# A change to a kernel

A Trainium2 kernel in raw Bass. Each change is traced through the code before it is run; then its result is given, and at the end why.

## The inputs

From the reference program:

~~~python
kernel_name = 'mk_perceiver_d1_seqx_r2_e5a53f'
~~~

The reference program's inputs, by name, type and shape:

~~~text
x: float32 [4, 128, 512]
ctx_1024: float32 [4, 2048, 512]
mask_BxS2_bf1: bool [4, 2048]
L0_xattn_Wq: float32 [512, 512]
L0_xattn_Wk: float32 [512, 512]
L0_xattn_Wv: float32 [512, 512]
L0_xattn_Wo: float32 [512, 512]
L0_xattn_bo: float32 [512]
L0_xattn_g1: float32 [512]
L0_xattn_b1: float32 [512]
L0_xattn_g2: float32 [512]
L0_xattn_b2: float32 [512]
L0_attn_Wq: float32 [512, 512]
L0_attn_bq: float32 [512]
L0_attn_Wk: float32 [512, 512]
L0_attn_bk: float32 [512]
L0_attn_Wv: float32 [512, 512]
L0_attn_bv: float32 [512]
L0_attn_Wo: float32 [512, 512]
L0_attn_bo: float32 [512]
L0_ffn_ln_gamma: float32 [512]
L0_ffn_ln_beta: float32 [512]
L0_ffn_gate_w: float32 [8, 512]
L0_ffn_w1: float32 [8, 1024, 512]
L0_ffn_w2: float32 [8, 512, 1024]
~~~

## The kernel

This version passes the check below. Parts that the changes do not touch are left out, as marked.

~~~python
from contextlib import ExitStack
import numpy as np
import concourse.bass as bass
from concourse import mybir
F32, F16, U8 = mybir.dt.float32, mybir.dt.float16, mybir.dt.uint8
ALU, ACT, AX = mybir.AluOpType, mybir.ActivationFunctionType, mybir.AxisListType
P = 128
NB = 4
D = 512
NC = D // P
TOK = NB * P
KEYS = 2048
NKT = KEYS // P
HEADS, HD = 16, 32
HPG = P // HD
NG = HEADS // HPG
NPAIR = NKT // 2
# ... lines 18 to 28 left out
KB = 512
NKB = KEYS // KB
# ... lines 31 to 33 left out
def attention_steps():
    def scores(g, p):
        return [("s", g, p, 0), ("s", g, p, 1)]
    steps = []
    for kt in range(2, 8):
        n = RAW // 2 + kt - 2
        if n > 2:
            steps.append(("ln", n))
        steps += [("t", 2 * n), ("t", 2 * n + 1)] + [("v", kt, c) for c in range(NC)]
    assert 2 * n + 1 == NKT - 1
    steps += [("k", 0, kb) for kb in range(NKB)] + [("v", kt, c) for kt in (8, 9) for c in range(NC)]
    steps += [("k", 1, 0), ("next ln", 0), ("next ln", 1)] + [("k", 1, kb) for kb in (1, 2, 3)]
    steps += [("next load", 0), ("next load", 1)]
    p1 = [[("p1", g, j, kb) for h in range(2) for j in range(HPG) for kb in (2 * h, 2 * h + 1)] for g in range(NG)]
    for kt in range(10, 14):
        for c in range(NC):
            steps += [("v", kt, c), p1[0].pop(0)]
    steps += [("v", 14, c) for c in range(NC)] + [("mt", 0)] + [("v", 15, c) for c in (0, 1)]
    steps += scores(0, 0) + scores(0, 1) + [("v", 15, c) for c in (2, 3)]
    for g in range(NG):
        for p in range(NPAIR):
            if (g, p) == (NG - 1, NPAIR - 1):
                steps.append(("presum", g))
# ... lines 57 to 60 left out
            if (g, p) == (2, NPAIR - 1):
                steps += tiles + work[:1] + [("mt", 3)] + work[1:]
                continue
            for n in range(5):
                steps += work[n:n + 1] + tiles[n:n + 1]
            if g < 2 and p >= NPAIR - 3:
                steps.append(("k", g + 2, p - NPAIR + 3))
            if p == 1 and g:
                steps.append(("den", g - 1))
        if g < NG - 1:
            steps.append(("sums", g))
        if g < 2:
            steps += [("mt", g + 1), ("k", g + 2, 3)] + scores(g + 1, 0) + scores(g + 1, 1)
        if g == 2:
            steps += scores(3, 0) + scores(3, 1)
    assert not any(p1)
    return steps + [("next t", 0), ("next t", 1), ("sums", NG - 1), ("next t", 2), ("next t", 3)] + \
# ... lines 78 to 80 left out
def maxima_first(steps):
    order = list(steps)
    for step in [step for step in steps if step[0] == "k" and step[1] > 1]:
# ... lines 84 to 90 left out
def last_steps():
    steps = []
    for step in attention_steps():
        if not step[0].startswith("next "):
            steps.append(step)
        if step in SPLITS:
            n = 2 * SPLITS.index(step)
            steps += [("spl", n), ("spl", n + 1)]
        if step == ("av", 2, 1, 1):
            steps.append(("xln",))
    return steps
# ... lines 102 to 115 left out
def cross_attention(nc, io, t, s):
    in_loop, at_end = attention_steps(), last_steps()
    ring = [("v", kt) for kt in AHEAD_V]
    ring += [step[:2] if step[0] == "v" else step for step in in_loop
             if step[0] in ("k", "mt") or (step[0] == "v" and step[2] == 0) or (step[0] == "p1" and step[1] > 0)]
    assert len(ring) % 2 == 0
    PER_BATCH = {"v": NKT, "k": NG * NKB, "p1": NG * HPG * NKB, "mt": NG}
# ... lines 123 to 125 left out
    with ExitStack() as ctx:
        def sb(name, shape, dt=F32):
            return ctx.enter_context(nc.sbuf_tensor(name, shape, dt))
        def sem(name):
            return ctx.enter_context(nc.semaphore(name))
# ... lines 131 to 143 left out
        vals = sb("vals", [P, NKT, D])
        k_f = sb("k_f", [P, 2, KB])
        k_hi = [sb(f"k_hi{h}", [P, 2 * KB], F16) for h in range(2)]
        k_lo = [sb(f"k_lo{h}", [P, 2 * KB], F16) for h in range(2)]
        mpart = sb("mpart", [P, HPG, NKB])
        mgroup = sb("mgroup", [P, 2, HPG])
        pT = sb("pT", [P, PT, 2 * KB])
        acc_pool, acc_dve, acc = sb("acc_pool", [P, 2 * KB]), sb("acc_dve", [P, 2 * KB]), sb("acc", [P, KB])
# ... lines 152 to 158 left out
        mask_ones, mask_neg = t.k_stack[0][0:NB, 2, :], t.k_stack[0][0:NB, 3, :]
        q_f = k_f
        bo_bc = acc
        ps_s = [ctx.enter_context(nc.psum_tensor(f"ps_s{i}", [P, 2 * KB], F32)) for i in range(2)]
        ps_r = [ctx.enter_context(nc.psum_tensor(f"ps_r{i}", [P, KB], F32)) for i in range(2)]
        ps_o = [ctx.enter_context(nc.psum_tensor(f"ps_o{i}", [P, KB], F32)) for i in range(2)]
        raw_in = [sem(f"raw_in{i}") for i in range(RAW)]
        stat_dve, var_dve, normed = sem("c_stat"), sem("c_var"), sem("c_normed")
        pool_pow = sem("c_pow")
        tr, tr_hi, tr_lo = sem("c_tr"), sem("c_tr_hi"), sem("c_tr_lo")
        v_mm, v_out = sem("v_mm"), sem("v_out")
        k_mm, k_f_out, k_hi_out, k_lo_out = sem("k_mm"), sem("k_f_out"), sem("k_hi_out"), sem("k_lo_out")
        k_in = [[sem(f"k_in{u}{h}") for h in range(2)] for u in range(2)]
        mask_in = sem("c_mask_in")
        p1_mm, p1_max, m_max, mt_mm, m_row = (sem("p1_mm"), sem("p1_max"), sem("m_max"), sem("mt_mm"),
                                                        sem("m_row"))
        s_mm, exp_done, av_mm = sem("s_mm"), sem("exp_done"), sem("av_mm")
        pool_add, dve_first, dve_second, dve_third, sums_done = (sem("pool_add"), sem("dve_first"), sem("dve_second"),
                                                                 sem("dve_third"), sem("sums_done"))
        den_mm, rden_done, norm_out, fin = sem("den_mm"), sem("rden_done"), sem("norm_out"), sem("fin")
        op_mm, x_done = sem("op_mm"), sem("x_done")
        self_in = [sem(f"self_in{i}") for i in range(4)]
        def p1_bank(step, n):
            if step[1] == 0:
                return ps_s[n % 2][:, KB * (n // 2 % 2):KB * (n // 2 % 2 + 1)]
            return ps_r[ring_place(step) % 2][:, :]
        split_hi, split_lo = sem("split_hi"), sem("split_lo")
        x_in, w_in, vec_in, bo_in = sem("x_in"), [sem(f"w_in{i}") for i in range(4)], sem("vec_in"), sem("bo_in")
        const = sem("const")
        x_st, x_var, x_pow, x_normed = sem("x_st"), sem("x_var"), sem("x_pow"), sem("x_normed")
        gains_done, w_hi, w_lo = sem("gains_done"), sem("w_hi"), sem("w_lo")
        x_tr, x_tr_hi, x_tr_lo = sem("x_tr"), sem("x_tr_hi"), sem("x_tr_lo")
        bias_mm, bias_out = sem("bias_mm"), sem("bias_out")
        q_mm, q_out, q_hi_s, q_lo_s = sem("q_mm"), sem("q_out"), sem("q_hi_s"), sem("q_lo_s")
        mask_u8_in, mask_done, mask_rows_out, placed = (sem("mask_u8_in"), sem("mask_done"), sem("mask_rows_out"),
                                                        sem("placed"))
        folded = [(0, w_raw[0], wq_hi, wq_lo), (2, w_raw[2], t.wv_hi, t.wv_lo), (3, w_raw[0], wo_hi, wo_lo),
                  (1, w_raw[1], t.wk_hi, t.wk_lo)]
        PLACED = 16 * 3 * HPG
        CONSTS = 5
        def self_weight(n, half):
            i, c = n // NC, n % NC
            if half == "raw":
# ... lines 202 to 208 stand in the diff
            def load(b, kt):
                sp.dma_start(raw[:, kt % RAW, :],
                             io.context[bass.ds(b * NKT + kt, 1), :, :].rearrange("o p c -> (o p) c")
                             ).then_inc(raw_in[kt % RAW], 16)
            def reload(step, b):
                for kt in (2 * step[1], 2 * step[1] + 1):
                    sp.wait_ge(normed, b * NKT + kt + 1)
                    load(b, kt + RAW)
            sp.dma_start(t.x[:, :, :], io.x.rearrange("b t c -> t b c")).then_inc(x_in, 16)
            sp.dma_start(vectors[:, :, :], io.vectors).then_inc(vec_in, 16)
            sp.dma_start(t.ident[:, :], io.ident).then_inc(x_in, 16)
            sp.dma_start(w_raw[0], chunked(io.wqT)).then_inc(w_in[0], 16)
            for kt in range(RAW):
                load(0, kt)
            sp.dma_start(w_raw[2], chunked(io.wvT)).then_inc(w_in[2], 16)
            sp.dma_start(w_raw[1], chunked(io.wkT)).then_inc(w_in[1], 16)
            sp.dma_start(mask_u8[:, :], io.mask).then_inc(mask_u8_in, 16)
            sp.dma_start(bo_bc[:, :], io.xbo.partition_broadcast(P)).then_inc(bo_in, 16)
            sp.wait_ge(w_lo, 1)
            sp.wait_ge(bias_mm, 1)
            sp.dma_start(w_raw[0], chunked(io.woT)).then_inc(w_in[3], 16)
            for n in AHEAD_LN:
                reload(("ln", n), 0)
            sp.wait_ge(mask_done, 1)
            sp.wait_ge(const, CONSTS)
            sp.dma_start(io.mask_rows[:, 0, :], mask_ones).then_inc(mask_rows_out, 16)
            sp.dma_start(io.mask_rows[:, 1, :], mask_neg).then_inc(mask_rows_out, 16)
            for part_sem, k, part in ((q_hi_s, 0, q_hi), (q_hi_s, 2, q_hi), (q_lo_s, 1, q_lo)):
                sp.wait_ge(part_sem, NG)
                for j in range(HPG):
                    heads = t.q_stack[HD * k:HD * (k + 1), :, :].rearrange("p (g j) n -> p j g n", j=HPG)
                    sp.dma_start(heads[:, j, :, :], part[HD * j:HD * (j + 1), :, :]).then_inc(placed, 16)
            reload(("ln", 2), 0)
            def self_weight_in(i):
                sp.dma_start((raw, xn)[i % 2][:, :, :], chunked((io.a_wqT, io.a_wkT, io.a_wvT, io.a_woT)[i])
                             ).then_inc(self_in[i], 16)
            def one_batch(b, steps):
                for step in steps:
                    step, bb = of_batch(step, b)
                    if step[0] == "load" or (step[0] == "ln" and (bb is b or step[1] > AHEAD_LN[-1])):
                        if steps is in_loop or step[1] + RAW // 2 < NKT // 2:
                            reload(step, bb)
                    if step[0] == "k" and step[2] % 2 == 1:
# ... lines 252 to 254 left out
                        if (g, h) == (0, 0) and steps is at_end:
                            sp.wait_ge(tr, NB * NKT)
# ... lines 257 to 265 left out
                        for j in range(HPG):
                            for k, part in enumerate((k_hi[h], k_hi[h], k_lo[h])):
                                sp.dma_start(t.k_stack[u][HD * k:HD * (k + 1), j, 2 * KB * h:2 * KB * (h + 1)],
                                             part[HD * j:HD * (j + 1), :]).then_inc(k_in[u][h], 16)
            with sp.Fori(0, NB - 1) as b:
                one_batch(b, in_loop)
# ... lines 272 to 276 left out
        def _(pool):
            def deviations(n, b):
                two = slice(2 * (n % 2), 2 * (n % 2) + 2)
                pool.wait_ge(var_dve, b * (NKT // 2) + n + 1)
                for k, (x, y, op) in enumerate(((mv[:, two, 1], t.eps[:, 0:2], ALU.add),
# ... lines 282 to 284 left out
                    pool.wait_ge(pool_pow, (b * (NKT // 2) + n) * 3 + k + 1)
# ... lines 286 to 305 left out
            def one_batch(b, steps):
                n_add = 0
                for step in steps:
                    step, bb = of_batch(step, b)
                    if step[0] == "ln":
                        deviations(step[1], bb)
                    if step[0] == "xln":
                        self_deviations(nc, pool, t, s, 0)
                    if step == ("presum", NG - 1) or (step[0] == "sums" and step[1] < NG - 1):
                        g = step[1]
                        if g:
                            pool.wait_ge(dve_second, b * NG + g)
                        for p in range(1, POOL_ADDS[g] + 1):
                            pool.wait_ge(exp_done, b * NG * NPAIR + NPAIR * g + p + 1)
                            nc.gpsimd.tensor_tensor(acc_pool[:, :], pT[:, 0, :] if p == 1 else acc_pool[:, :],
                                                    pT[:, p % PT, :], ALU.add).then_inc(pool_add, 1)
                            n_add += 1
                            pool.wait_ge(pool_add, b * sum(POOL_ADDS) + n_add)
            with pool.Fori(0, NB - 1) as b:
                one_batch(b, in_loop)
            one_batch(NB - 1, at_end)
        @block.vector
        def _(v):
            def statistics(kt, b):
                v.wait_ge(raw_in[kt % RAW], (b * (NKT // RAW) + kt // RAW + 1) * 16)
                nc.vector.bn_stats(stats[:, kt % 4, :], raw[:, kt % RAW, :]).then_inc(stat_dve, 1)
            def variances(n, b):
                v.wait_ge(stat_dve, b * NKT + 2 * n + 2)
                nc.vector.memset(carrier[:, :], 0.0)
                for kt in (2 * n, 2 * n + 1):
                    last = nc.vector.bn_aggr(mv[:, kt % 4, :], stats[:, kt % 4, :])
                last.then_inc(var_dve, 1)
            def normalise(n, b):
                v.wait_ge(pool_pow, (b * (NKT // 2) + n + 1) * 3)
                for kt in (2 * n, 2 * n + 1):
                    if kt >= RAW:
                        v.wait_ge(tr, b * NKT + kt - RAW + 1)
                    nc.vector.tensor_scalar(xn[:, kt % RAW, :], raw[:, kt % RAW, :], mv[:, kt % 4, 0:1],
                                            rstd[:, kt % 4:kt % 4 + 1], ALU.subtract,
                                            ALU.mult).then_inc(normed, 1)
            def low_half(kt, b):
                if 2 <= kt < NKT - 2 and kt % 2 == 0:
                    statistics(kt + 2, b)
                    statistics(kt + 3, b)
# ... lines 350 to 356 stand in the diff
                    statistics(2 * n, b)
                    statistics(2 * n + 1, b)
                    variances(n, b)
                for n in AHEAD_LN:
                    normalise(n, b)
            def low_weight(n):
                i, w, hi, lo = folded[n]
                v.wait_ge(w_hi, n + 1)
                for c in range(NC):
                    last = nc.vector.scalar_tensor_tensor(out=lo[:, c, :], in0=w[:, c, :],
                                                          scalar=gains[:, i, c:c + 1] if i < 3 else W_SCALE,
                                                          in1=hi[:, c, :], op0=ALU.mult, op1=ALU.subtract)
                last.then_inc(w_lo, 1)
            v.wait_ge(x_in, 32)
            for k, src in enumerate((t.x, hat)):
                for b in range(NB):
                    nc.vector.bn_stats(x_stats[:, b, :], src[:, b, :]).then_inc(x_st, 1)
                v.wait_ge(x_st, NB * (k + 1))
                for b in range(NB):
                    last = nc.vector.bn_aggr(x_mv[:, k, b, :], x_stats[:, b, :])
                last.then_inc(x_var, 1)
                if k == 0:
                    v.wait_ge(vec_in, 16)
                    for i in range(3):
                        nc.vector.tensor_scalar(gains[:, i, :], vectors[:, min(i, 1), :], W_SCALE, None,
                                                ALU.mult).then_inc(gains_done, 1)
                v.wait_ge(x_var, k + 1)
                v.wait_ge(x_pow, 2 * k + 2)
                for b in range(NB):
                    nc.vector.tensor_scalar(hat[:, b, :], src[:, b, :], x_mv[:, k, b, 0:1],
                                            x_rstd[:, k, b:b + 1], ALU.subtract, ALU.mult).then_inc(x_normed, 1)
                v.wait_ge(x_normed, NB * (k + 1))
            v.wait_ge(gains_done, 3)
            low_weight(0)
            for b in range(NB):
                v.wait_ge(x_tr_hi, b + 1)
                nc.vector.tensor_tensor(xT_lo[:, :, P * b:P * (b + 1)],
                                        ps_s[b % 2][:, KB:2 * KB].rearrange("p (c n) -> p c n", c=NC),
                                        xT_hi[:, :, P * b:P * (b + 1)], ALU.subtract).then_inc(x_tr_lo, 1)
            first_tiles(0)
            v.wait_ge(mask_u8_in, 16)
            nc.vector.tensor_scalar(mask_neg, mask_u8[:, :], 1.0, -MASKED, ALU.subtract, ALU.mult).then_inc(mask_done, 1)
            low_weight(1)
# ... lines 400 to 412 left out
            def one_batch(b, steps):
                n_p1 = 0
                for step in maxima_first(steps):
# ... lines 416 to 424 left out
                    elif kind == "k":
                        g, kb = step[1:]
                        n = NKB * g + kb
                        h, half = kb // 2, slice(KB * (kb % 2), KB * (kb % 2 + 1))
                        v.wait_ge(k_hi_out, b * NG * NKB + n + 1)
                        nc.vector.tensor_tensor(k_lo[h][:, half], k_f[:, kb % 2, :], k_hi[h][:, half],
# ... lines 431 to 442 left out
                    elif kind in ("presum", "sums"):
# ... lines 444 to 458 left out
                        nc.vector.tensor_tensor(acc_dve[:, :], acc_dve[:, :], acc_pool[:, :],
                                                ALU.add).then_inc(dve_second, 1)
                        v.wait_ge(dve_second, b * NG + g + 1)
                        if g:
                            v.wait_ge(den_mm, b * NG + g)
                        nc.vector.tensor_tensor(acc[:, :], acc_dve[:, 0:KB], acc_dve[:, KB:2 * KB],
                                                ALU.add).then_inc(sums_done, 1)
                    elif kind == "den":
                        g = step[1]
                        v.wait_ge(den_mm, b * NG + g + 1)
                        nc.vector.reciprocal(rden[:, :], ps_o[g % 2][:, P:2 * P]).then_inc(rden_done, 1)
                        v.wait_ge(rden_done, b * NG + g + 1)
                        nc.vector.tensor_tensor(oT[:, g, :], ps_o[g % 2][:, 0:P], rden[:, :],
                                                ALU.mult).then_inc(norm_out, 1)
                        v.wait_ge(norm_out, b * NG + g + 1)
                        nc.vector.tensor_scalar(oT[:, g, :], oT[:, g, :], vbias[:, g:g + 1], A_SCALE,
                                                ALU.add, ALU.mult).then_inc(fin, 1)
                        v.wait_ge(split_hi, b * NG + g + 1)
                        nc.vector.tensor_tensor(oT_lo[:, g, :], oT[:, g, :], oT_hi[:, g, :],
                                                ALU.subtract).then_inc(split_lo, 1)
                    elif kind == "op":
                        v.wait_ge(op_mm, b + 1)
                        here = t.x[:, bass.ds(b, 1), :].rearrange("p o c -> p (o c)")
                        nc.vector.scalar_tensor_tensor(out=here, in0=ps_s[0][:, KB:2 * KB], scalar=UNSCALE, in1=here,
                                                       op0=ALU.mult, op1=ALU.add).then_inc(x_done, 1)
                    elif kind == "xln":
                        for b_ in range(NB - 1):
                            nc.vector.bn_stats(t.a_stats[:, b_, :], t.x[:, b_, :]).then_inc(s.a_st, 1)
                        v.wait_ge(s.a_st, NB - 1)
                        for b_ in range(NB - 1):
                            last = nc.vector.bn_aggr(t.a_mv[:, b_, :], t.a_stats[:, b_, :])
                        last.then_inc(s.a_var, 1)
                    elif kind == "spl":
                        n = step[1]
                        v.wait_ge(s.self_hi, n + 1)
                        nc.vector.scalar_tensor_tensor(out=self_weight(n, "lo"), in0=self_weight(n, "raw"),
                                                       scalar=W_SCALE, in1=self_weight(n, "hi"), op0=ALU.mult,
                                                       op1=ALU.subtract).then_inc(s.self_lo, 1)
            with v.Fori(0, NB - 1) as b:
                one_batch(b, in_loop)
            one_batch(NB - 1, at_end)
        @block.scalar
        def _(act):
# ... lines 502 to 508 stand in the diff
                nc.scalar.activation(vals[:, kt, :], ps_r[ring_place(("v", kt)) % 2][:, :], ACT.Copy,
                                     scale=UNSCALE).then_inc(v_out, 1)
            def high_weight(n):
                i, w, hi, lo = folded[n]
                act.wait_ge(w_in[i], 16)
                for c in range(NC):
                    last = nc.scalar.activation(hi[:, c, :], w[:, c, :], ACT.Copy,
                                                scale=gains[:, i, c:c + 1] if i < 3 else W_SCALE)
                last.then_inc(w_hi, 1)
            def bias_columns_out(i, n):
                act.wait_ge(bias_mm, n)
                bank, at = bias_bank(i)
                nc.scalar.activation((qbias, kbias, vbias)[i][:, :], bank[:, at:at + NG], ACT.Copy).then_inc(bias_out, 1)
                act.wait_ge(bias_out, n)
            act.wait_ge(gains_done, 3)
            high_weight(0)
            for b in range(NB):
                act.wait_ge(x_tr, b + 1)
                nc.scalar.activation(xT_hi[:, :, P * b:P * (b + 1)],
                                     ps_s[b % 2][:, KB:2 * KB].rearrange("p (c n) -> p c n", c=NC),
                                     ACT.Copy).then_inc(x_tr_hi, 1)
            high_weight(1)
            bias_columns_out(0, 1)
            high_weight(2)
            for g in range(NG):
                act.wait_ge(q_mm, g + 1)
                if g >= 2:
                    act.wait_ge(q_lo_s, g - 1)
                nc.scalar.activation(q_f[:, g % 2, :], ps_o[g % 2][:, :], ACT.Identity, bias=qbias[:, g:g + 1],
                                     scale=UNSCALE).then_inc(q_out, 1)
                act.wait_ge(q_out, g + 1)
                nc.scalar.activation(q_hi[:, g, :], q_f[:, g % 2, :], ACT.Copy).then_inc(q_hi_s, 1)
            for kt in AHEAD_T:
                high_half(kt, 0)
            bias_columns_out(2, 2)
            high_weight(3)
            for kt in AHEAD_V:
                values_out(kt, 0)
            bias_columns_out(1, 3)
            def one_batch(b, steps):
                def exp(g, p):
                    n = NPAIR * g + p
                    act.wait_ge(s_mm, b * NG * NPAIR + n + 1)
# ... lines 552 to 559 left out
                    nc.scalar.activation(pT[:, p % PT, :], ps_s[p % 2][:, :], ACT.Exp,
                                         scale=SM_SCALE).then_inc(exp_done, 1)
                for step in steps:
                    step, bb = of_batch(step, b)
                    kind = step[0]
                    if kind == "t":
                        high_half(step[1], bb)
                    elif kind == "v" and step[2] == NC - 1:
                        values_out(step[1], bb)
                    elif kind == "k":
                        g, kb = step[1:]
                        n = NKB * g + kb
                        h, half = kb // 2, slice(KB * (kb % 2), KB * (kb % 2 + 1))
                        act.wait_ge(k_mm, b * NG * NKB + n + 1)
                        if n >= 2:
                            act.wait_ge(k_lo_out, b * NG * NKB + n - 1)
                        nc.scalar.activation(k_f[:, kb % 2, :], ps_r[ring_place(step) % 2][:, :], ACT.Identity,
                                             bias=kbias[:, g:g + 1], scale=UNSCALE).then_inc(k_f_out, 1)
                        act.wait_ge(k_f_out, b * NG * NKB + n + 1)
                        if g:
                            act.wait_ge(k_in[(g - 1) % 2][h], (b * 2 + (g - 1) // 2 + 1) * KIN)
                        nc.scalar.activation(k_hi[h][:, half], k_f[:, kb % 2, :], ACT.Copy).then_inc(k_hi_out, 1)
                    elif kind == "mt":
                        g = step[1]
                        act.wait_ge(mt_mm, b * NG + g + 1)
                        nc.scalar.activation(
                            t.q_stack[SHIFT_ROW:SHIFT_ROW + 1, HPG * g:HPG * (g + 1), bass.ds(b * P, P)],
                            ps_r[ring_place(step) % 2][SHIFT_ROW:SHIFT_ROW + 1, :].rearrange("o (j n) -> o j n", j=HPG),
                            ACT.Copy, scale=-1.0).then_inc(m_row, 1)
                    elif kind == "s" and step[3] == 1:
                        exp(*step[1:3])
                    elif kind == "den":
                        g = step[1]
                        act.wait_ge(fin, b * NG + g + 1)
                        nc.scalar.activation(oT_hi[:, g, :], oT[:, g, :], ACT.Copy).then_inc(split_hi, 1)
                    elif kind == "spl":
                        n = step[1]
                        act.wait_ge(self_in[n // NC], 16)
                        nc.scalar.activation(self_weight(n, "hi"), self_weight(n, "raw"), ACT.Copy,
                                             scale=W_SCALE).then_inc(s.self_hi, 1)
            with act.Fori(0, NB - 1) as b:
                one_batch(b, in_loop)
            one_batch(NB - 1, at_end)
        @block.tensor
# ... lines 604 to 613 stand in the diff
            def ring_bank(step, b):
                n = ring_place(step)
                kind = ring[n - 2][0]
                if n >= 2:
                    before = sum(r[0] == kind for r in ring[:n - 1]) + (HPG * NKB if kind == "p1" else 0)
                    pe.wait_ge(released[kind], b * PER_BATCH[kind] + before)
                return ps_r[n % 2]
            def values_quarter(kt, c, b):
                if c == 0:
                    ring_bank(("v", kt), b)
                    pe.wait_ge(tr_lo, b * NKT + kt + 1)
                bank, keys = ps_r[ring_place(("v", kt)) % 2], slice(P * kt, P * (kt + 1))
                nc.tensor.matmul(bank[:, :], cT_hi[:, c, keys], t.wv_hi[:, c, :], start=(c == 0), stop=False)
                nc.tensor.matmul(bank[:, :], cT_hi[:, c, keys], t.wv_lo[:, c, :], start=False, stop=False)
                last = nc.tensor.matmul(bank[:, :], cT_lo[:, c, keys], t.wv_hi[:, c, :], start=False,
                                        stop=(c == NC - 1))
                if c == NC - 1:
                    last.then_inc(v_mm, 1)
            def bias_columns(i):
                pe.wait_ge(w_in[i], 16)
                bank, at = bias_bank(i)
                for g in range(NG):
                    for c in range(NC):
                        last = nc.tensor.matmul(bank[:, at + g:at + g + 1],
                                                w_raw[i][:, c, P * g:P * (g + 1)],
                                                vectors[:, 2 + min(i, 1), c:c + 1], start=(c == 0), stop=(c == NC - 1))
                last.then_inc(bias_mm, 1)
            pe.wait_ge(vec_in, 16)
            bias_columns(0)
            pe.wait_ge(x_in, 32)
            for b in range(NB):
                pe.wait_ge(x_normed, NB + b + 1)
                if b >= 2:
                    pe.wait_ge(x_tr_lo, b - 1)
                for c in range(NC):
                    last = nc.tensor.transpose(ps_s[b % 2][:, KB + P * c:KB + P * (c + 1)], hat[:, b, P * c:P * (c + 1)],
                                               t.ident[:, :])
                last.then_inc(x_tr, 1)
            pe.wait_ge(w_lo, 1)
            pe.wait_ge(x_tr_lo, NB)
            for g in range(NG):
                if g >= 2:
                    pe.wait_ge(q_out, g - 1)
                col = slice(P * g, P * (g + 1))
                for c in range(NC):
                    nc.tensor.matmul(ps_o[g % 2][:, :], wq_hi[:, c, col], xT_hi[:, c, :], start=(c == 0), stop=False)
                    nc.tensor.matmul(ps_o[g % 2][:, :], wq_hi[:, c, col], xT_lo[:, c, :], start=False, stop=False)
                    last = nc.tensor.matmul(ps_o[g % 2][:, :], wq_lo[:, c, col], xT_hi[:, c, :], start=False,
                                            stop=(c == NC - 1))
                last.then_inc(q_mm, 1)
            for kt in AHEAD_T:
                transposes(kt, 0)
            bias_columns(2)
            pe.wait_ge(w_lo, 2)
            for kt in AHEAD_V:
                if kt == 1:
# ... lines 670 to 675 stand in the diff
                for step in steps:
                    step, bb = of_batch(step, b)
                    kind = step[0]
                    if kind == "t":
                        transposes(step[1], bb)
                    elif kind == "v":
                        kt, c = step[1:]
                        values_quarter(kt, c, bb)
                    elif kind == "k":
                        g, kb = step[1:]
                        bank = ring_bank(step, b)
                        if kb == 0:
                            pe.wait_ge(tr_lo, b * NKT + NKT)
                            pe.wait_ge(w_lo, 4)
                        col, keys = slice(P * g, P * (g + 1)), slice(KB * kb, KB * (kb + 1))
                        for c in range(NC):
                            nc.tensor.matmul(bank[:, :], t.wk_hi[:, c, col], cT_hi[:, c, keys], start=(c == 0), stop=False)
                            nc.tensor.matmul(bank[:, :], t.wk_hi[:, c, col], cT_lo[:, c, keys], start=False, stop=False)
                            last = nc.tensor.matmul(bank[:, :], t.wk_lo[:, c, col], cT_hi[:, c, keys], start=False,
                                                    stop=(c == NC - 1))
                        last.then_inc(k_mm, 1)
                    elif kind == "p1":
                        g, j, kb = step[1:]
                        if g:
                            ring_bank(step, b)
                        elif n_p1 >= 4:
                            pe.wait_ge(p1_max, b * PER_BATCH["p1"] + n_p1 - 3)
                        bank = p1_bank(step, n_p1)
                        n_p1 += 1
                        if (g, j, kb) == (0, 0, 0):
                            pe.wait_ge(mask_in, (b + 1) * 16 * 2)
                            pe.wait_ge(placed, PLACED)
                            pe.wait_ge(const, CONSTS + 2)
                        if j == 0 and kb % 2 == 0:
                            pe.wait_ge(k_in[g % 2][kb // 2], (b * 2 + g // 2 + 1) * KIN)
                        nc.tensor.matmul(bank, t.q_stack[0:ROWS, HPG * g + j, bass.ds(b * P, P)],
                                         t.k_stack[g % 2][0:ROWS, j, KB * kb:KB * (kb + 1)],
                                         start=True, stop=True).then_inc(p1_mm, 1)
                    elif kind == "mt":
                        g = step[1]
                        bank = ring_bank(step, b)
                        pe.wait_ge(m_max, b * NG + g + 1)
                        for j in range(HPG):
                            last = nc.tensor.matmul(bank[SHIFT_ROW:SHIFT_ROW + 1, P * j:P * (j + 1)],
                                                    mgroup[:, g % 2, j:j + 1], t.ident[:, :], start=True, stop=True)
                        last.then_inc(mt_mm, 1)
                    elif kind == "s":
                        g, p, i = step[1:]
                        n = NPAIR * g + p
                        if n >= 2 and i == 0:
                            pe.wait_ge(exp_done, b * NG * NPAIR + n - 1)
                        if p == 0 and i == 0:
                            pe.wait_ge(m_row, b * NG + g + 1)
                        for j in range(HPG):
                            at = KB * i + P * j
                            kt = 2 * p + i
                            last = nc.tensor.matmul(ps_s[p % 2][:, at:at + P],
                                                    t.k_stack[g % 2][0:ROWS, j, P * kt:P * (kt + 1)],
                                                    t.q_stack[0:ROWS, HPG * g + j, bass.ds(b * P, P)],
                                                    start=True, stop=True)
                        if i == 1:
                            last.then_inc(s_mm, 1)
                    elif kind == "av":
                        g, p, i = step[1:]
                        if i == 0:
                            pe.wait_ge(exp_done, b * NG * NPAIR + NPAIR * g + p + 1)
                            if g >= 2 and p == 0:
                                pe.wait_ge(fin, b * NG + g - 1)
                        for j in range(HPG):
                            at = KB * i + P * j
                            head = HD * (HPG * g + j)
                            last = nc.tensor.matmul(ps_o[g % 2][HD * j:HD * (j + 1), 0:P],
                                                    vals[:, 2 * p + i, head:head + HD],
                                                    pT[:, p % PT, at:at + P], start=(p == 0 and i == 0),
                                                    stop=(p == NPAIR - 1 and i == 1))
                        if i == 1:
                            last.then_inc(av_mm, 1)
                    elif kind == "den":
                        g = step[1]
                        pe.wait_ge(sums_done, b * NG + g + 1)
                        for j in range(HPG):
                            last = nc.tensor.matmul(ps_o[g % 2][HD * j:HD * (j + 1), P:2 * P], t.ones32[:, :],
                                                    acc[:, P * j:P * (j + 1)], start=True, stop=True)
                        last.then_inc(den_mm, 1)
                    elif kind == "op":
                        to = ps_s[0][:, KB:2 * KB]
                        for g in range(NG):
                            pe.wait_ge(split_lo, b * NG + g + 1)
                            nc.tensor.matmul(to, oT_hi[:, g, :], wo_hi[:, g, :], start=(g == 0), stop=False)
                            nc.tensor.matmul(to, oT_hi[:, g, :], wo_lo[:, g, :], start=False, stop=False)
                            last = nc.tensor.matmul(to, oT_lo[:, g, :], wo_hi[:, g, :], start=False,
                                                    stop=(g == NG - 1))
                        last.then_inc(op_mm, 1)
            with pe.Fori(0, NB - 1) as b:
                one_batch(b, in_loop)
            one_batch(NB - 1, at_end)
def w1_part(n):
    return slice(n // 2, n // 2 + 1), slice(FF // 2 * (n % 2), FF // 2 * (n % 2 + 1))
def self_attention(nc, io, t, s):
    with ExitStack() as ctx:
        def sb(name, shape, dt=F32):
            return ctx.enter_context(nc.sbuf_tensor(name, shape, dt))
        def sem(name):
            return ctx.enter_context(nc.semaphore(name))
        w_hi = [t.cT_hi[:, :, D * i:D * (i + 1)] for i in range(4)]
        w_lo = [t.cT_lo[:, :, D * i:D * (i + 1)] for i in range(4)]
        bias = sb("a_bias", [P, 4, D])
        rope = sb("a_rope", [P, 2, HD])
        stats, mv, rstd = t.a_stats, t.a_mv, t.a_rstd
        hat = sb("a_hat", [P, NB, D])
        xT_hi, xT_lo = sb("a_xT_hi", [P, 2, NC, P], F16), sb("a_xT_lo", [P, 2, NC, P], F16)
        qk = sb("a_qk", [P, 2, D])
        vals = sb("a_vals", [P, 3, D])
        rot, cosed = sb("a_rot", [P, 2, D]), sb("a_cosed", [P, 2, D])
        qkT = sb("a_qkT", [P, 2, NG, P])
        m, rsum, rinv = sb("a_m", [P, HEADS]), sb("a_rsum", [P, HEADS]), sb("a_rinv", [P, HEADS])
        prob = sb("a_prob", [P, 2, HEADS, P])
        probT = sb("a_probT", [P, HEADS, P])
        oT_hi, oT_lo = sb("a_oT_hi", [P, NG, P], F16), sb("a_oT_lo", [P, NG, P], F16)
        y = sb("a_y", [P, D])
        m_stats, m_mv, m_rstd = sb("am_stats", [P, 2, 6]), sb("am_mv", [P, 2, 2]), sb("am_rstd", [P, 2])
        m_hat, gT = sb("am_hat", [P, 2, D]), sb("am_gT", [P, NC, P])
        ps_p = ctx.enter_context(nc.psum_tensor("a_psp", [P, HEADS, P], F32))
        ps_t = [ctx.enter_context(nc.psum_tensor(f"a_pst{i}", [P, HPG, P], F32)) for i in range(2)]
        ps_r = [ctx.enter_context(nc.psum_tensor(f"a_psr{i}", [P, D], F32)) for i in range(2)]
        misc_in = sem("a_misc_in")
        normed = sem("a_normed")
        tr, tr_hi, tr_lo = sem("a_tr"), sem("a_tr_hi"), sem("a_tr_lo")
        mm, biased = sem("a_mm"), sem("a_biased")
        cos_done, rot_done, roped = sem("a_cos"), sem("a_rot_s"), sem("a_roped")
        qk_tr, qk_tr_out = sem("a_qk_tr"), sem("a_qk_tr_out")
# ... lines 807 to 820 left out
        ring = [("x", 0, tr_lo, 1)]
        for step in STEPS:
# ... lines 823 to 836 left out
            if a is not None and a + 1 < NB:
                ring += [("x", a + 1, tr_lo, a + 2)]
# ... lines 839 to 845 left out
        def bank(kind, b):
            return ps_r[place[kind, b] % 2]
# ... lines 848 to 858 left out
        def _(pool):
# ... lines 860 to 869 left out
            for step in STEPS:
# ... lines 871 to 873 left out
                for i in range(2 if b is not None else 0):
# ... lines 875 to 880 left out
                    for half in range(2):
                        here, there = slice(HD // 2 * half, HD // 2 * (half + 1)), slice(HD // 2 * (1 - half), HD // 2 * (2 - half))
# ... lines 883 to 885 left out
                        pool.wait_ge(rot_done, 2 * n + half + 1)
# ... lines 887 to 889 left out
        def _(v):
# ... lines 891 to 913 left out
            def x_low(b):
                v.wait_ge(tr_hi, b + 1)
                nc.vector.tensor_tensor(xT_lo[:, b % 2, :, :], bank("x", b)[:, :].rearrange("p (c n) -> p c n", c=NC),
                                        xT_hi[:, b % 2, :, :], ALU.subtract).then_inc(tr_lo, 1)
# ... lines 918 to 929 left out
            def split_w1(n):
                c, half = w1_part(n)
                v.wait_ge(s.w1_hi, n + 1)
                nc.vector.scalar_tensor_tensor(out=t.w1_lo[:, c, half].rearrange("p c n -> p (c n)"),
                                               in0=t.w1_raw[:, c, half].rearrange("p c n -> p (c n)"), scalar=W_SCALE,
                                               in1=t.w1_hi[:, c, half].rearrange("p c n -> p (c n)"), op0=ALU.mult,
# ... lines 936 to 1010 left out
        def _(act):
# ... lines 1012 to 1023 left out
            for step in STEPS:
# ... lines 1025 to 1065 left out
                if step == NB - 1:
                    act.wait_ge(s.w1_in, 16)
                    for n in range(NF):
                        c_, half = w1_part(n)
                        nc.scalar.activation(t.w1_hi[:, c_, half], t.w1_raw[:, c_, half], ACT.Copy,
                                             scale=W_SCALE).then_inc(s.w1_hi, 1)
        @block.tensor
        def _(pe):
            def free_bank(kind, b):
# ... lines 1075 to 1077 left out
                return ps_r[n % 2]
# ... lines 1079 to 1096 left out
            for step in STEPS:
# ... lines 1098 to 1102 left out
                if a is not None:
                    pe.wait_ge(tr_lo, a + 1)
# ... lines 1105 to 1162 left out
def mixture(nc, io, t, s):
    with ExitStack() as ctx:
        def sb(name, shape, dt=F32):
            return ctx.enter_context(nc.sbuf_tensor(name, shape, dt))
        def sem(name):
            return ctx.enter_context(nc.semaphore(name))
# ... lines 1169 to 1187 left out
        tr, tr_hi, tr_lo, g_tr, g_out, g_mm, g_exp = (sem("m_tr"), sem("m_tr_hi"), sem("m_tr_lo"), sem("g_tr"),
# ... lines 1189 to 1222 left out
        def _(v):
# ... lines 1224 to 1229 left out
            for k, src in enumerate((t.x[:, last_b, :], hat[:, 0, :])):
# ... lines 1231 to 1238 left out
                if k == 0:
                    here = slice(P * last_b, P * NB)
                    v.wait_ge(tr_hi, 1)
                    nc.vector.scalar_tensor_tensor(out=xT_lo[:, :, here],
                                                   in0=ps_h[0][:, :].rearrange("p (c n) -> p c n", c=NC), scalar=A_SCALE,
                                                   in1=xT_hi[:, :, here], op0=ALU.mult, op1=ALU.subtract).then_inc(tr_lo, 1)
            def split_w1(n, e):
                c, half = w1_part(n)
                v.wait_ge(w1_hi_s, e * NF + n + 1)
                nc.vector.scalar_tensor_tensor(out=w1_lo[:, c, half].rearrange("p c n -> p (c n)"),
                                               in0=w1_raw[:, c, half].rearrange("p c n -> p (c n)"), scalar=W_SCALE,
                                               in1=w1_hi[:, c, half].rearrange("p c n -> p (c n)"), op0=ALU.mult,
# ... lines 1251 to 1302 left out
        def _(act):
            def split_w1(n, e):
                c, half = w1_part(n)
                if n == 0:
                    act.wait_ge(w1_in, (e + 1) * 16)
                nc.scalar.activation(w1_hi[:, c, half], w1_raw[:, c, half], ACT.Copy, scale=W_SCALE).then_inc(w1_hi_s, 1)
# ... lines 1309 to 1336 left out
        def _(pe):
# ... lines 1338 to 1377 left out
            pe.wait_ge(tr_lo, 1)
# ... lines 1379 to 1381 left out
def program(nc, io):
    with ExitStack() as ctx:
        def sb(name, shape, dt=F32):
            return ctx.enter_context(nc.sbuf_tensor(name, shape, dt))
# ... lines 1386 to 1394 left out
        with ExitStack() as cross:
            def cb(name, shape, dt=F32):
                return cross.enter_context(nc.sbuf_tensor(name, shape, dt))
# ... lines 1398 to 1408 left out
        s.gate_in, s.w1_in, s.w2_in, s.w1_hi, s.w1_lo = [
            ctx.enter_context(nc.semaphore(name))
# ... lines 1411 to 1415 left out
def kernel(**inputs):
# ... lines 1417 to 1433 left out
    tiles = np.asarray(inputs["ctx_1024"]).reshape(NB * NKT, P, D)
# ... lines 1435 to 1462 left out
~~~

## The check

Each version is built for the chip and then run in the instruction-level simulator with its race detector on. The run must end, and the outputs must be finite and agree with the reference within bounds. A version can fail by a data race, a semaphore race, a deadlock, NaN or inf, wrong values, a read of memory that it has not written, or a refusal by the build. The simulator fills memory that was never written with NaN and refuses most reads of bytes that still belong to an earlier tile.

## Change 1, to the kernel above

~~~diff
--- before.py
+++ after.py
@@ -202,7 +202,10 @@
                 return (raw, xn)[i % 2][:, c, :]
             return (cT_hi if half == "hi" else cT_lo)[:, c, D * i:D * (i + 1)]
         def bias_bank(i):
-            return (ps_s[1], KB) if i == 1 else (ps_r[1], NG * i)
+            return (ps_o[0], 0) if i == 1 else (ps_r[1], NG * i)
+        def t_bank(kt):
+            half = kt // 2 % 2
+            return ps_s[kt % 2][:, KB * half:KB * (half + 1)]
         block = ctx.enter_context(nc.Block())
         @block.sync
         def _(sp):
@@ -350,7 +353,7 @@
                     variances(kt // 2 + 1, b)
                 v.wait_ge(tr_hi, b * NKT + kt + 1)
                 nc.vector.tensor_tensor(cT_lo[:, :, P * kt:P * (kt + 1)],
-                                        ps_s[kt % 2][:, 0:KB].rearrange("p (c n) -> p c n", c=NC),
+                                        t_bank(kt).rearrange("p (c n) -> p c n", c=NC),
                                         cT_hi[:, :, P * kt:P * (kt + 1)], ALU.subtract).then_inc(tr_lo, 1)
             def first_tiles(b):
                 for n in AHEAD_LN:
@@ -502,7 +505,7 @@
             def high_half(kt, b):
                 act.wait_ge(tr, b * NKT + kt + 1)
                 nc.scalar.activation(cT_hi[:, :, P * kt:P * (kt + 1)],
-                                     ps_s[kt % 2][:, 0:KB].rearrange("p (c n) -> p c n", c=NC),
+                                     t_bank(kt).rearrange("p (c n) -> p c n", c=NC),
                                      ACT.Copy).then_inc(tr_hi, 1)
             def values_out(kt, b):
                 act.wait_ge(v_mm, b * NKT + kt + 1)
@@ -604,10 +607,10 @@
         def _(pe):
             def transposes(kt, b):
                 pe.wait_ge(normed, b * NKT + kt + 1)
-                if kt >= 2:
-                    pe.wait_ge(tr_lo, b * NKT + kt - 1)
+                if kt >= 4:
+                    pe.wait_ge(tr_lo, b * NKT + kt - 3)
                 for c in range(NC):
-                    last = nc.tensor.transpose(ps_s[kt % 2][:, P * c:P * (c + 1)],
+                    last = nc.tensor.transpose(t_bank(kt)[:, P * c:P * (c + 1)],
                                                xn[:, kt % RAW, P * c:P * (c + 1)], t.ident[:, :])
                 last.then_inc(tr, 1)
             released = {"v": v_out, "k": k_f_out, "p1": p1_max, "mt": m_row}
@@ -670,6 +673,7 @@
                     pe.wait_ge(bias_out, 2)
                 for c in range(NC):
                     values_quarter(kt, c, 0)
+            pe.wait_ge(q_out, NG)
             bias_columns(1)
             def one_batch(b, steps):
                 n_p1 = 0
~~~

### Trace

1. The hunks, in order.
 - `bias_bank(1)` moves from `(ps_s[1], KB)` to `(ps_o[0], 0)`. A new `t_bank(kt)` gives `ps_s[kt % 2]`, half `kt // 2 % 2`.
 - DVE `low_half` reads `t_bank(kt)`.
 - ACT `high_half` reads `t_bank(kt)`.
 - PE `transposes` writes `t_bank(kt)`, and its wait changes from `kt >= 2`, `tr_lo >= b*NKT+kt-1` to `kt >= 4`, `tr_lo >= b*NKT+kt-3`.
 - PE gains `pe.wait_ge(q_out, NG)` before `bias_columns(1)`.

2. Geometry. `ps_s[i]` is [128, 1024] fp32, or 4 KiB per partition, which is two 2 KiB banks. Each half of 512 columns is one bank. `ps_s` takes four banks, `ps_r` two and `ps_o` two, making eight; nothing grows. The rotation is as follows.
 - kt=0: `ps_s[0]` low.
 - kt=1: `ps_s[1]` low.
 - kt=2: `ps_s[0]` high.
 - kt=3: `ps_s[1]` high.
 - kt=4: `ps_s[0]` low again.
 Operands stay legal: four 128-column fp32 transposes fill one bank, and ACT and DVE may read PSUM.

3. Reuse distance inside a batch. For kt=4 the wait is `tr_lo >= b*16+1`, so kt=0 has been subtracted. For kt=6 it is `b*16+3`, so kt=2 is finished. For kt=15 it is `b*16+12`, so kt=11 (same bank: 11%2=1, 11//2%2=1) is finished. DVE's `low_half` waits `tr_hi`, so `tr_lo` also covers the ACT read. Four-deep rotation closes.

4. Prologue use of the high halves. The x transposes write `ps_s[b % 2][:, KB:...]`, read by ACT and then DVE. Before the q matmuls PE executes `pe.wait_ge(x_tr_lo, NB)`, and `transposes(kt, 0)` for `AHEAD_T` come later in the same PE program. The assertion `2 * n + 1 == NKT - 1` with kt=7 gives RAW/2+5=7, so RAW=4 and the loop's own `t` steps start at 4; tiles 0 to 3 are the ahead tiles. Tiles 2 and 3 may therefore enter the high banks: closed by `x_tr_lo, NB`.

5. The moved bias. Is `ps_o[0]` free when `bias_columns(1)` writes columns 0 to 3? Its last reader is ACT's `q_f` for g=2, incrementing `q_out` to 3; the added wait asks for 4. `q_out` is fed before `AHEAD_T` on ACT and needs nothing from this point of PE, so no cycle arises. `bias_columns(1)` is the third increment of `bias_mm`, and ACT's `bias_columns_out(1, 3)` waits for 3 and reads the same `bias_bank(1)`. The next writer of `ps_o[0]` is `av` for g=0, gated by `exp_done`; ACT reaches an `exp` only after `act.wait_ge(bias_out, n)` with n=3. Closed.

6. p1 of group 0 uses all four halves, and its first four matmuls have no `p1_max` wait. The earlier `k` step with kb=0 has `pe.wait_ge(tr_lo, b * NKT + NKT)`, so all sixteen tiles have been read. Closed.

7. The ahead tiles of the next batch: `("next t", 0), ("next t", 1), ("sums", NG - 1), ("next t", 2), ("next t", 3)`. These have kt below 4 and hence no `tr_lo` wait. Could they overwrite scores still being read? The last two score pairs are (3,6) in `ps_s[0]` and (3,7) in `ps_s[1]`. PE has already run `av` for (3,7), which waits `exp_done >= b*32+32`. Both halves of both tensors are drained. Closed for the write side.

8. What follows `next t 2` on the same bank? PE's `op` step has `to = ps_s[0][:, KB:2 * KB]`. That is exactly `t_bank(2)`. Before the change `next t 2` lived in `ps_s[0][:, 0:KB]`, disjoint from `op`. Is `op` inside the loop? `op_mm` and `x_done` count one per batch (`v.wait_ge(op_mm, b + 1)`, `t.x[:, bass.ds(b, 1), :]`), and `xln` in the last batch reads the first three batches of `t.x`, so each loop trip produces its own `op`. It needs `split_lo` of g=3, hence `den` 3, hence `sums` 3. The tail in lines 78 to 80 is left out, but the visible list ends with `next t 3` and continues with `+ \`, and neither `den` 3 nor `op` appears among the printed steps.

9. Could `op` instead stand before `next t 2`? Lines 57 to 60 are left out, but they build the per-pair work ahead of the final list. `sums` 3 stands in the final list just before `next t 2`, and `den` 3 needs `sums_done`, so `den` 3 and `op` come after it. With the two list entries adjacent, they follow `next t 3`.

10. Trip b=0, by hand. PE transposes tile 2 of batch 1 into `ps_s[0]` high, and `tr` becomes 16+3=19. ACT waits for 19 and reads the bank into `cT_hi`; `tr_hi` becomes 19. DVE then reads the same bank in `low_half`; `tr_lo` becomes 19. PE meanwhile goes on to tile 3, `den` 3 and `op`. Which PE wait demands `tr_lo >= 19`?
 - `next t 3` waits only `normed`.
 - `den` 3 waits `sums_done >= 4`; DVE does `sums` 3 before tile 2's `low_half`.
 - Any ahead `v` quarters ask `tr_lo >= 16+kt+1`. The loop holds v steps for kt 2 to 15, so the ahead ones are 0 and 1, giving at most 18.
 - `op` with g=0 waits `split_lo >= 1`, long satisfied.

11. So does the later `split_lo >= 4` help? DVE computes it in `den` 3, after tile 2's subtraction, and it would order the two. But it guards only the g=3 matmuls. The g=0 matmul, `start=(g == 0)`, writes the whole bank first, along with those of g=1 and g=2. The missing edge is therefore real: a PE write against the ACT and DVE reads of tile 2. The Trainium skill (PSUM page) says that two engines on one bank and quadrant are not arbitrated and raise a collision, with wrong data for readers.

12. Could any unseen step kind carry the edge? The PE handlers for t, v, k, p1, mt, s, av, den and op are printed, with their waits. `ring_bank` waits count `v_out`, `k_f_out`, `p1_max` and `m_row`; none of those implies tile 2's `low_half`. If ahead `v` work fell between, it would only add time.

13. The reverse direction: tile 6 of the next batch writes `ps_s[0]` high after DVE read the `op` result. Its `normed` wait for tile 6 is produced by DVE's normalisation for n=3, issued in the next loop trip after `op` on the strict FIFO the skill gives VectorE. This closes. The final batch drops every `next` step, so only the three loop trips are exposed.

14. Weighing. The four-bank rotation, prologue and bias move hold. The `op` accumulation into `ps_s[0][:, KB:2 * KB]` is unordered against the ACT and DVE reads of the next batch's tile 2, first met in trip b=0. A wrong value could follow, but the race detector meets the conflict first. The forecast is a data race on that PSUM bank.

Verdict before the run: it fails with a data race (chance of passing: 8 in 100).

### Result

The version failed with a data race.

~~~text
PsumBankConflict: PSUM bank conflict (core 0): PE WRITE(ps_s0) and the earlier Activation READ(ps_s0) both use PSUM bank 1, partitions 0-31, and nothing orders them: the earlier instruction is Activation instruction #137 and engine PE is only synchronized with Activation instructions through #136.
Prior Instruction I-2701 : ACT Activation wait:S[c_tr]>=R[Activation_tmp_2698] out=[dt.float16@cT_hi_set+256:[[8192, 128], [2048, 4], [1, 128]]] in=[dt.float32@ps_s0_set+512:[[1024, 128], [1, 512]], 0, 1, 0] func=ActivationFunctionType.Copy  update:S[c_tr_hi]++1
Current Instruction I-4879 :  PE Matmult wait:S[split_lo]>=R[PE_tmp_3701] out=[dt.float32@ps_s0_set+512:[[1024, 128], [1, 512]]] in=[dt.float16@wo_hi_set:[[2048, 128], [1, 512]], dt.float16@oT_hi_set:[[512, 128], [1, 128]]] start_tensor_calc=True stop_tensor_calc=False tile_size=(128, 128) tile_position=(0, 0) 
~~~

## Trying a fix

Steps 10 and 11 found this. The prior Activation read at `ps_s0_set+512` into `cT_hi_set+256` is the next batch's tile 2; the current PE write is `op` g=0, carrying only `split_lo`. A repair needs `tr_lo` through tile 2, only where `next t` runs.

~~~diff
--- before.py
+++ after.py
@@ -764,4 +764,6 @@
                     elif kind == "op":
                         to = ps_s[0][:, KB:2 * KB]
+                        if steps is in_loop:
+                            pe.wait_ge(tr_lo, b * NKT + NKT + 3)
                         for g in range(NG):
                             pe.wait_ge(split_lo, b * NG + g + 1)
~~~

The count b*16+19 is reached by DVE's subtraction of tile 2, which itself follows ACT's read, so both readers precede `op`. The last batch stops at 64 and skips the wait. Deadlock is unlikely: `op` already needs DVE's later `den` 3 result through `split_lo`. The remaining risk is the return direction, tile 6 against DVE's read of `op`, which rests on `normed` and on left-out step positions. Chance of passing: 88 in 100.

The patched version passed the check.

The run confirms that the wait orders `op` behind both readers of tile 2, and that neither a deadlock nor a second conflict shows in the simulator; the patched version was not run on a chip. The patch cures the fault. It gives up only the freedom of `op`'s g=0 to g=2 matmuls to run before tile 2 is read. That DVE runs tile 2's `low_half` before its `den` 3 rests on DVE's `t` handler and the tail of the step list, which are left out. The four-bank rotation and the moved bias stay.

## Why change 1 failed

The deciding rule is that of the Trainium skill's PSUM page: two engines on one bank and quadrant need ordering, whichever bytes they touch. Before the change every tile stood in `ps_s[kt % 2][:, 0:KB]`, a different bank from `op`'s, and that disjointness protected these lines. On a chip an overlap raises a collision and spoils the reads, and a late read takes `op`'s sums; not run.

The trace in hindsight. Steps 8, 10 and 11 decided it and hold. The result bears out what steps 8 and 9 inferred about the left-out tail: `op` does run after `next t 2`, with nothing between that orders it against the tile's readers. Step 7 leaned on the unprinted placing of the last `av`, and step 13 on DVE's unprinted `ln` handler. The patched version passes in the simulator, so no second conflict was reported there; it settles nothing about the chip.

To carry over. When a rotating PSUM buffer is widened onto a bank that another step already uses, list every other access to that bank in the loop, and for each pair on different engines find the wait that orders the two, in both directions. For an accumulation that follows the new readers, that wait must hold back the first matmul, not only the last.
